# Edge phase reworked: running maximum carried from step to step, one-hot edge tiles built from a short iota and per-window bases, value buffers four deep

A Trainium2 kernel in raw Bass, reviewed for correctness before it was run.

## The reference

~~~python
import numpy as np
import jax
import jax.numpy as jnp
def _softmax(x, axis=-1):
    return jax.nn.softmax(x, axis=axis)
def _gelu(x):
    return jax.nn.gelu(x, approximate=True)
def _silu(x):
    return jax.nn.silu(x)
def _sigmoid(x):
    return jax.nn.sigmoid(x)
def _layernorm(x, axis=-1, eps=1e-05):
    m = jnp.mean(x, axis=axis, keepdims=True)
    v = jnp.var(x, axis=axis, keepdims=True)
    return (x - m) / jnp.sqrt(v + eps)
def _scatter_add(tgt, idx, src, axis=0):
    return tgt.at[idx].add(src)
def _segment_sum(src, seg, n):
    return jax.ops.segment_sum(src, seg, n)
kernel_name = 'mk_gnn_preln_d2_gnn_r8_94b1e1'
def setup_inputs(seed: int=0):
    np.random.seed(seed)
    _w = jnp.asarray
    def _rec_inputs():
        import jax
        import jax.numpy as jnp
        _gk = jax.random.key(seed)
        x = -0.0003713 + 1 * jax.random.normal(jax.random.fold_in(_gk, 1), (6250, 256), jnp.float32)
        src = jax.random.randint(jax.random.fold_in(_gk, 2), (200000,), 0, 6250, jnp.int32)
        dst = jnp.minimum((6250 * jax.random.uniform(jax.random.fold_in(_gk, 3), (200000,)) ** 2.0).astype(jnp.int32), 49999)
        _o = jnp.argsort(dst, stable=True)
        src = src[_o]
        dst = dst[_o]
        return (x, src, dst)
    x, src, dst = _rec_inputs()
    def _L0_gnn_setup():
        import jax, jax.numpy as jnp
        import numpy as np
        N, F, H, D = (6250, 256, 4, 64)
        E = 100000
        LN_EPS = 1e-05
        def _layernorm(x, g, b):
            mu = jnp.mean(x, axis=-1, keepdims=True)
            var = jnp.mean(jnp.square(x - mu), axis=-1, keepdims=True)
            return (x - mu) * jax.lax.rsqrt(var + LN_EPS) * g + b
        key = jax.random.key(seed)
        ks = jax.random.split(key, 12)
        s = 1.0 / np.sqrt(F)
        return {'feat': jax.random.normal(ks[0], (N, F), dtype=jnp.float32), 'src': jax.random.randint(ks[1], (E,), 0, N, dtype=jnp.int32), 'dst': jax.random.randint(ks[2], (E,), 0, N, dtype=jnp.int32), 'Wq': jax.random.uniform(ks[3], (F, H * D), jnp.float32, -s, s), 'Wk': jax.random.uniform(ks[4], (F, H * D), jnp.float32, -s, s), 'Wv': jax.random.uniform(ks[5], (F, H * D), jnp.float32, -s, s), 'ln_g': jnp.ones((F,), jnp.float32), 'ln_b': jnp.zeros((F,), jnp.float32), 'W1': jax.random.uniform(ks[6], (F, 4 * F), jnp.float32, -s, s), 'b1': jnp.zeros((4 * F,), jnp.float32), 'alpha': jnp.full((4 * F,), 0.25, jnp.float32), 'W2': jax.random.uniform(ks[7], (4 * F, F), jnp.float32, -s / 2.0, s / 2.0), 'b2': jnp.zeros((F,), jnp.float32)}
    _L0_gnn_all = _L0_gnn_setup()
    _L0_gnn_in = {k: v for k, v in _L0_gnn_all.items() if k in ('Wq', 'Wk', 'Wv', 'ln_g', 'ln_b', 'W1', 'b1', 'alpha', 'W2', 'b2')}
    del _L0_gnn_all
    def _L1_gnn_setup():
        import jax, jax.numpy as jnp
        import numpy as np
        N, IN_CH, HEADS, OUT_CH, E = (6250, 256, 4, 64, 100000)
        key = jax.random.key(seed)
        k1, k2, k3, k4, k5 = jax.random.split(key, 5)
        x = jax.random.normal(k1, (N, IN_CH), dtype=jnp.float32)
        edge_index = jax.random.randint(k2, (2, E), 0, N, dtype=jnp.int64)
        bw = float(np.sqrt(6.0 / (IN_CH + HEADS * OUT_CH)))
        ba = float(np.sqrt(6.0 / (HEADS + OUT_CH)))
        weight = jax.random.uniform(k3, (IN_CH, HEADS * OUT_CH), jnp.float32, -bw, bw)
        attn_l = jax.random.uniform(k4, (HEADS, OUT_CH), jnp.float32, -ba, ba)
        attn_r = jax.random.uniform(k5, (HEADS, OUT_CH), jnp.float32, -ba, ba)
        return {'x': x, 'edge_index': edge_index, 'weight': weight, 'attn_l': attn_l, 'attn_r': attn_r}
    _L1_gnn_all = _L1_gnn_setup()
    _L1_gnn_in = {k: v for k, v in _L1_gnn_all.items() if k in ('weight', 'attn_l', 'attn_r')}
    del _L1_gnn_all
    return {'x': x, 'src': src, 'dst': dst, 'L0_gnn_Wq': _L0_gnn_in['Wq'], 'L0_gnn_Wk': _L0_gnn_in['Wk'], 'L0_gnn_Wv': _L0_gnn_in['Wv'], 'L0_gnn_ln_g': _L0_gnn_in['ln_g'], 'L0_gnn_ln_b': _L0_gnn_in['ln_b'], 'L0_gnn_W1': _L0_gnn_in['W1'], 'L0_gnn_b1': _L0_gnn_in['b1'], 'L0_gnn_alpha': _L0_gnn_in['alpha'], 'L0_gnn_W2': _L0_gnn_in['W2'], 'L0_gnn_b2': _L0_gnn_in['b2'], 'L1_gnn_weight': _L1_gnn_in['weight'], 'L1_gnn_attn_l': _L1_gnn_in['attn_l'], 'L1_gnn_attn_r': _L1_gnn_in['attn_r']}
def reference(x, src, dst, L0_gnn_Wq, L0_gnn_Wk, L0_gnn_Wv, L0_gnn_ln_g, L0_gnn_ln_b, L0_gnn_W1, L0_gnn_b1, L0_gnn_alpha, L0_gnn_W2, L0_gnn_b2, L1_gnn_weight, L1_gnn_attn_l, L1_gnn_attn_r):
    import jax
    import jax.numpy as jnp
    def _L0_gnn_ref(feat, src, dst, Wq, Wk, Wv, ln_g, ln_b, W1, b1, alpha, W2, b2):
        import jax, jax.numpy as jnp
        import numpy as np
        N, F, H, D = (6250, 256, 4, 64)
        E = 100000
        LN_EPS = 1e-05
        def _layernorm(x, g, b):
            mu = jnp.mean(x, axis=-1, keepdims=True)
            var = jnp.mean(jnp.square(x - mu), axis=-1, keepdims=True)
            return (x - mu) * jax.lax.rsqrt(var + LN_EPS) * g + b
        feat_c = jax.lax.stop_gradient(feat)
        q = (feat @ Wq).reshape(N, H, D)
        k = (feat_c @ Wk).reshape(N, H, D)
        v = (feat_c @ Wv).reshape(N, H, D)
        e = jnp.einsum('ehd,ehd->eh', k[src], q[dst]) / jnp.sqrt(jnp.float32(H * D))
        emax = jax.ops.segment_max(e, dst, num_segments=N)
        ex = jnp.exp(e - emax[dst])
        denom = jax.ops.segment_sum(ex, dst, num_segments=N)
        a = ex / denom[dst]
        m = v[src] * a[..., None]
        ft2 = jax.ops.segment_sum(m, dst, num_segments=N).reshape(N, F)
        rst = ft2 + feat
        rst = _layernorm(rst, ln_g, ln_b)
        h = rst @ W1 + b1
        h = jnp.where(h > 0, h, alpha * h)
        ffn = h @ W2 + b2
        rst = _layernorm(rst + ffn, ln_g, ln_b)
        return rst
    def _L1_gnn_ref(x, edge_index, weight, attn_l, attn_r):
        import jax, jax.numpy as jnp
        import numpy as np
        N, IN_CH, HEADS, OUT_CH, E = (6250, 256, 4, 64, 100000)
        heads, out_ch = attn_l.shape
        n = x.shape[0]
        xt = jnp.matmul(x, weight).reshape(-1, heads, out_ch)
        row, col = (edge_index[0], edge_index[1])
        alpha_l = jnp.einsum('ehd,hd->eh', xt[row], attn_l)
        alpha_r = jnp.einsum('ehd,hd->eh', xt[col], attn_r)
        alpha = jax.nn.softmax(jax.nn.leaky_relu(alpha_l + alpha_r, 0.01), axis=1)
        tmp = jnp.einsum('nh,nhd->nd', alpha[:n], xt[col[:n]])
        out = jnp.broadcast_to(tmp[:, None, :], (n, heads, out_ch))
        return out.reshape(n, heads * out_ch)
    edge_index = jnp.stack([src, dst])
    h = jnp.maximum(_layernorm(x, axis=-1), 0.0)
    x = x + _L0_gnn_ref(h, src, dst, L0_gnn_Wq, L0_gnn_Wk, L0_gnn_Wv, L0_gnn_ln_g, L0_gnn_ln_b, L0_gnn_W1, L0_gnn_b1, L0_gnn_alpha, L0_gnn_W2, L0_gnn_b2)
    h = jnp.maximum(_layernorm(x, axis=-1), 0.0)
    x = x + _L1_gnn_ref(h, edge_index, L1_gnn_weight, L1_gnn_attn_l, L1_gnn_attn_r)
    return x
_drawn_inputs = setup_inputs
def setup_inputs(seed=0):
    import zlib
    import numpy as np
    out = dict(_drawn_inputs(seed))
    spreads = {'L0_gnn_ln_g': (1.0, 0.2),
     'L0_gnn_ln_b': (0.0, 0.1),
     'L0_gnn_b1': (0.0, 0.382),
     'L0_gnn_alpha': (0.25, 0.6),
     'L0_gnn_b2': (0.0, 0.1)}
    factors = {'L0_gnn_Wq': 8.0, 'L0_gnn_Wk': 8.0}
    for name, (base, spread) in spreads.items():
        noise = np.random.default_rng([zlib.crc32(name.encode()), seed]).standard_normal(out[name].shape)
        drawn = base * np.exp(spread * noise) if base else spread * noise
        out[name] = jnp.asarray(drawn.astype(out[name].dtype))
    for name, factor in factors.items():
        out[name] = (out[name] * factor).astype(out[name].dtype)
    return out
~~~

## The kernel before

This version passed the check below.

Parts that the change does not touch are left out, as marked.

~~~python
import concourse.bass as bass
from concourse import mybir
from contextlib import ExitStack
fp32 = mybir.dt.float32
i32 = mybir.dt.int32
ALU = mybir.AluOpType
ACT = mybir.ActivationFunctionType
AX = mybir.AxisListType.X
P = 128
N, F = 6250, 256
H, D = 4, 64
HID = 4 * F
E = 200000
NT = -(-N // P)
TAIL = N - (NT - 1) * P
NTE = NT + 1
G = 4
EG = G * P
NG = -(-E // EG)
NROW = NG * G
NCH = -(-NROW // P)
NS = NG + NT - 1
W = D + 1
U = 4
BIG = 1.0e30
PAD_DST = 8191
EPS = 1e-5
SCALE = 1.0 / 16.0
# ... lines 29 to 42 left out
def wait(eng, sem, value):
    if isinstance(value, int) and value <= 0:
        return
    eng.wait_ge(sem, value)
def bcast(ap, axis, n):
    shape = list(ap.shape)
    shape[axis] = n
    return ap.broadcast_to(shape)
def gnn_kernel(nc, x, src, dst, Wq, Wk, Wv, ln_g, ln_b, W1, b1, alpha, W2, b2, weight, attn_l, attn_r, out):
    kv_tab = nc.dram_tensor("kv_tab", (NT * P, 2 * F), fp32, kind="Internal").ap()
    h_tab = nc.dram_tensor("h_tab", (NT * P, F), fp32, kind="Internal").ap()
    xt_tab = nc.dram_tensor("xt_tab", (NT * P, F + H), fp32, kind="Internal").ap()
    al_tab = nc.dram_tensor("al_tab", (NT * P, H), fp32, kind="Internal").ap()
    dst_pad = nc.dram_tensor("dst_pad", (NROW * P,), i32, kind="Internal").ap()
    src_pad = nc.dram_tensor("src_pad", (NROW * P,), i32, kind="Internal").ap()
    flag_tab = nc.dram_tensor("flag_tab", (NROW, P), fp32, kind="Internal").ap()
    meta_tab = nc.dram_tensor("meta_tab", (P, NG * 3 * G), fp32, kind="Internal").ap()
    T = Names()
# ... lines 61 to 66 left out
    with ExitStack() as ctx:
        T.arena = ctx.enter_context(nc.sbuf_tensor("arena", [P, 52600], fp32))
        T.psum = ctx.enter_context(nc.psum_tensor("psum", [P, 8, 512], fp32))
        c = Names()
        at = 0
        def keep(shape, dt=fp32):
            nonlocal at
            size = 1
            for n in shape[1:]:
                size *= n
            at += size
            return carve(T.arena, at - size, shape, dt)
        c.acc = keep([P, NTE * H * W])
        c.ident = keep([P, P])
        c.win_nodes = keep([P, NS])
        c.nt_row = keep([1, NS + 1], i32)
        c.ea_row = keep([1, NS + 1], i32)
        c.iota_nodes = keep([P, NTE * P])
        c.base = at
        T.c = c
        schedule_phase(nc, T)
        feature_phase(nc, T)
        edge_phase(nc, T)
        node_phase(nc, T)
        output_phase(nc, T)
def schedule_phase(nc, T):
    c = T.c
    at = c.base
    dst_i = carve(T.arena, at, [P, NCH, P], i32); at += NCH * P
    src_i = carve(T.arena, at, [P, NCH, P], i32); at += NCH * P
    dst_f = carve(T.arena, at, [P, NCH, P]); at += NCH * P
    src_f = carve(T.arena, at, [P, NCH, P]); at += NCH * P
    start = carve(T.arena, at, [P, NCH, P]); at += NCH * P
    end = carve(T.arena, at, [P, NCH, P]); at += NCH * P
    meta = carve(T.arena, at, [P, NCH * P // G, 3 * G]); at += NCH * P * 3
    meta_i = meta.bitcast(i32)
    last = carve(T.arena, at, [NT - 1, NG, 3 * G]); at += NG * 3 * G
    less = carve(T.arena, at, [NT - 1, NG]); at += NG
    iota_row = c.iota_nodes[:, 0:P]
    part = carve(T.arena, at, [P, 1]); at += 1
    limit = carve(T.arena, at, [P, 1]); at += 1
    turn = carve(T.arena, at, [P, 1]); at += 1
    reach = carve(T.arena, at, [NT - 1, NS]); at += NS
    ones = carve(T.arena, at, [NT - 1, P]); at += P
    nt_f = carve(T.arena, at, [P, NS]); at += NS
    ea_f = carve(T.arena, at, [1, NS]); at += NS
    ps = T.psum
    full = E // P
# ... lines 115 to 117 left out
    with ExitStack() as ctx:
        def sem(name):
            return ctx.enter_context(nc.semaphore(name))
# ... lines 121 to 125 left out
        def _(sp):
            sp.wait_ge(pads_set, 2)
            for lst, tile in ((T.dst, dst_i), (T.src, src_i)):
                sp.dma_start(tile[:, 0:NCH - 1, :], lst[0:(NCH - 1) * P * P].rearrange("(c p f) -> p c f", p=P, f=P)).then_inc(edges_in, 16)
                sp.dma_start(tile[0:full_last, NCH - 1, :], lst[(NCH - 1) * P * P:full * P].rearrange("(p f) -> p f", f=P)).then_inc(edges_in, 16)
                sp.dma_start(tile[full_last:full_last + 1, NCH - 1, 0:rest], lst[full * P:E].unsqueeze(0)).then_inc(edges_in, 16)
            sp.wait_ge(edges_in, 6 * 16)
            sp.dma_start(T.dst_pad[0:(NCH - 1) * P * P].rearrange("(c p f) -> p c f", p=P, f=P), dst_i[:, 0:NCH - 1, :]).then_inc(padded_out, 16)
# ... lines 134 to 136 left out
            sp.dma_start(T.flag_tab[(NCH - 1) * P:NROW, :], start[0:rows_last, NCH - 1, :]).then_inc(flags_out, 16)
            sp.wait_ge(meta_built, 3 * NCH)
            sp.dma_start(T.meta_tab[:, :], meta[:, 0:NG, :].rearrange("p a b -> p (a b)")).then_inc(meta_out, 16)
            sp.wait_ge(meta_out, 16)
            sp.dma_start(last[:, :, :].rearrange("p a b -> p (a b)"), T.meta_tab[P - 1:P, :].broadcast_to([NT - 1, NG * 3 * G])).then_inc(last_in, 16)
            sp.wait_ge(padded_out, 32)
            sp.wait_ge(flags_out, 32)
        @block.gpsimd
        def _(pool):
            nc.gpsimd.iota(c.iota_nodes[:, :], pattern=[[1, NTE * P]], base=0, channel_multiplier=0,
                           allow_small_or_imprecise_dtypes=True).then_inc(iotas, 1)
            nc.gpsimd.iota(part[:, :], pattern=[[0, 1]], base=0, channel_multiplier=1,
                           allow_small_or_imprecise_dtypes=True).then_inc(iotas, 1)
        @block.vector
        def _(v):
            done = [0]
            def link(ins):
                done[0] += 1
                ins.then_inc(dve, 1)
# ... lines 156 to 161 left out
            v.wait_ge(iotas, 2)
            nc.vector.tensor_scalar(c.ident[:, :], iota_row, part[:, 0:1], None, ALU.is_equal).then_inc(consts, 1)
            link(nc.vector.tensor_scalar(limit[:, :], part[:, :], 1.0, float(P), ALU.add, ALU.mult))
            v.wait_ge(edges_in, 6 * 16)
            link(nc.vector.tensor_copy(dst_f[:, :, :], dst_i[:, :, :]))
            link(nc.vector.tensor_copy(src_f[:, :, :], src_i[:, :, :]))
            link(nc.vector.tensor_tensor(end[:, :, 0:P - 1], dst_f[:, :, 1:P], dst_f[:, :, 0:P - 1], ALU.not_equal))
            nc.vector.tensor_scalar(start[:, :, 1:P], end[:, :, 0:P - 1], -BIG, None, ALU.mult).then_inc(flags_set, 1)
            for k in range(NCH):
                v.wait_ge(transposed, k + 1)
                rows = slice(k * P // G, (k + 1) * P // G)
                bank = ps[:, k % 2, 0:3 * P].rearrange("p (w a t) -> p w a t", w=3, t=G)
                nc.vector.tensor_copy(meta_i[:, rows, 0:G], bank[:, 0]).then_inc(meta_built, 1)
                nc.vector.tensor_copy(meta[:, rows, G:2 * G], bank[:, 1]).then_inc(meta_built, 1)
                nc.vector.tensor_copy(meta[:, rows, 2 * G:3 * G], bank[:, 2]).then_inc(meta_built, 1)
            v.wait_ge(last_in, 16)
            link(nc.vector.tensor_scalar(less[:, :], last[:, :, 2 * G - 1], limit[0:NT - 1, 0:1], None, ALU.is_lt))
            link(nc.vector.tensor_reduce(turn[0:NT - 1, :], less[:, :], AX, ALU.add))
            link(nc.vector.tensor_scalar(turn[0:NT - 1, :], turn[0:NT - 1, :], part[0:NT - 1, 0:1], 1.0, ALU.add, ALU.add))
            nc.vector.tensor_scalar(reach[:, :], c.iota_nodes[0:NT - 1, 0:NS], turn[0:NT - 1, 0:1], None, ALU.is_ge).then_inc(reached, 1)
            v.wait_ge(nt_counted, 1)
            link(nc.vector.tensor_copy(nt_f[:, :], ps[:, 2, 0:NS]))
            link(nc.vector.tensor_scalar(c.win_nodes[:, :], nt_f[:, :], float(P), part[:, 0:1], ALU.mult, ALU.add))
            link(nc.vector.tensor_copy(c.nt_row[0:1, 0:NS], nt_f[0:1, :]))
            link(nc.vector.tensor_tensor(ea_f[:, :], c.iota_nodes[0:1, 0:NS], nt_f[0:1, :], ALU.subtract))
            link(nc.vector.tensor_copy(c.ea_row[0:1, 0:NS], ea_f[:, :]))
        @block.tensor
        def _(pe):
            pe.wait_ge(consts, 1)
            pe.wait_ge(flags_set, 1)
            for k in range(NCH):
                if k >= 2:
                    pe.wait_ge(meta_built, 3 * (k - 1))
                for w, tile in enumerate((src_f, dst_f, end)):
                    t = nc.tensor.transpose(ps[:, k % 2, w * P:(w + 1) * P], tile[:, k, :], c.ident[:, :])
                t.then_inc(transposed, 1)
            pe.wait_ge(reached, 1)
            nc.tensor.matmul(ps[:, 2, 0:NS], ones[:, :], reach[:, :], start=True, stop=True).then_inc(nt_counted, 1)
def feature_phase(nc, T):
    c = T.c
    at = c.base
    c.q = carve(T.arena, at, [P, NTE, F]); at += NTE * F
    wall = carve(T.arena, at, [P, 2, 3 * F]); at += 6 * F
# ... lines 205 to 214 left out
    X = c.acc[:, 0:NT * F].rearrange("p (t f) -> p t f", f=F)
    ps = T.psum
    LOADS = 4
    PER = (NT - 1) // LOADS
    with ExitStack() as ctx:
        def sem(name):
            return ctx.enter_context(nc.semaphore(name))
# ... lines 222 to 236 left out
        def _(sp):
# ... lines 238 to 244 left out
            def body(t, b, turn):
                sp.wait_ge(h_ready, t + 1)
                sp.dma_start(T.h_tab[bass.ds(t * P, P), :], hs[:, b, :]).then_inc(h_out[b], 16)
                sp.wait_ge(kv_ready, t + 1)
                rows = T.kv_tab[bass.ds(t * P, P), :]
                sp.dma_start(rows, kv[:, b, :]).then_inc(kv_out[b], 16)
            tiles(sp, body)
            for stored in (h_out, kv_out):
# ... lines 253 to 255 left out
        def _(v):
# ... lines 257 to 262 left out
            for k in range(LOADS):
                v.wait_ge(x_in[k], 16)
                with v.Fori(k * PER, (k + 1) * PER) as t:
                    nc.vector.bn_stats(stats[:, bass.ds(t, 1), :].rearrange("p a b -> p (a b)"),
                                       X[:, bass.ds(t, 1), :].rearrange("p a b -> p (a b)")).then_inc(normed, 1)
            v.wait_ge(x_in[LOADS], 16)
            nc.vector.bn_stats(stats[:, NT - 1, :], X[:, NT - 1, :]).then_inc(normed, 1)
# ... lines 270 to 276 left out
            link(nc.vector.scalar_tensor_tensor(var[:, :], var[:, :], 1.0 / F, half[:, :], ALU.mult, ALU.add))
            nc.vector.tensor_scalar(var[:, :], var[:, :], EPS, None, ALU.add).then_inc(var_ready, 1)
            v.wait_ge(std_ready, 1)
            link(nc.vector.reciprocal(rstd[:, :], std[:, :]))
            nc.vector.scalar_tensor_tensor(nmr[:, :], mean[:, :], -1.0, rstd[:, :], ALU.mult, ALU.mult).then_inc(norm_ready, 1)
            def body(t, b, turn):
                v.wait_ge(hT_ps, t + 1)
# ... lines 284 to 287 left out
                wait(v, kv_out[b], 16 * turn)
                nc.vector.tensor_copy(kv[:, b, :], ps[:, 4 + b, :]).then_inc(kv_ready, 1)
            tiles(v, body)
            v.wait_ge(h_ready, NT)
            nc.vector.memset(c.acc[:, :], 0.0).then_inc(acc_clear, 1)
        @block.scalar
        def _(act):
            act.wait_ge(var_ready, 1)
            nc.scalar.activation(std[:, :], var[:, :], ACT.Sqrt).then_inc(std_ready, 1)
            act.wait_ge(norm_ready, 1)
            def body(t, b, turn):
                wait(act, hT_ps, t - 1)
                wait(act, h_out[b], 16 * turn)
                nc.scalar.activation(hs[:, b, :], X[:, bass.ds(t, 1), :].rearrange("p a b -> p (a b)"), ACT.Relu,
                                     bias=nmr[:, bass.ds(t, 1)], scale=rstd[:, bass.ds(t, 1)]).then_inc(h_ready, 1)
                act.wait_ge(q_ps, t + 1)
                nc.scalar.activation(c.q[:, bass.ds(t, 1), :].rearrange("p a b -> p (a b)"), ps[:, 2 + b, 0:F],
                                     ACT.Copy, scale=SCALE).then_inc(q_ready, 1)
            tiles(act, body)
        @block.tensor
# ... lines 308 to 326 left out
def edge_phase(nc, T):
    c = T.c
    at = c.base + NTE * F
    def take(shape, dt=fp32):
        nonlocal at
# ... lines 332 to 334 left out
        at += size
        return carve(T.arena, at - size, shape, dt)
    kv = take([P, U, G * 2 * F]).rearrange("p u (g f) -> p u g f", g=G)
    nodes = take([P, U, EG], i32)
    hot_w = take([P, U, EG])
    hot_e = take([P, U, EG]).rearrange("p u (g w) -> p u g w", g=G)
    meta = take([P, U, 3 * G])
    flags = take([16, U, P])
    prod = take([P, G, F])
    pv = take([P, 2, G * H * W]).rearrange("p u (g h w) -> p u g h w", g=G, h=H)
    score = take([P, 2, G * H])
    runmax = take([16, P])
    ends = take([P, G, H + 1])
    absent = take([P, G])
    grpmax = take([P, G, H])
    newmax = take([P, H])
    fall = take([P, H])
    shift = take([P, G * H])
    decay = take([P, U, H])
    top = take([P, NTE * H]).rearrange("p (t h) -> p t h", h=H)
    assert at <= 52600, at
    ps = T.psum
    qe = [ps[:, 2 * b:2 * b + 2, :].rearrange("p b (g f) -> p (b g) f", f=F) for b in range(2)]
    sums = [ps[:, 4 + b, 0:H * W] for b in range(2)]
    scoreT = ps[0:16, 6, 0:P]
    endsT = ps[:, 6, P:P + 16]
    grp = ps[:, 7, 0:G * (H + 1)].rearrange("p (g k) -> p g k", g=G)
    ref = ps[:, 7, 64:64 + G * H]
    acc = c.acc.rearrange("p (t h w) -> p t h w", h=H, w=W)
    LAST = NS + 4
    with ExitStack() as ctx:
        def sem(name):
            return ctx.enter_context(nc.semaphore(name))
# ... lines 368 to 377 left out
        block = ctx.enter_context(nc.Block())
        def loop(eng, total, body, before=None):
            whole = total // U
            for i in range(U):
# ... lines 382 to 385 left out
            for i in range((whole - 1) * U, total):
                body(i, i % U, i // U, None)
        def load(eng, row, s):
            return eng.value_load(row[0:1, bass.ds(s, 1)] if not isinstance(s, int) else row[0:1, s:s + 1],
                                  min_val=0, max_val=NG - 1 if row is c.ea_row else NT - 1)
        @block.sync
        def _(sp):
            def body(s, u, turn, _):
                ea = load(sp, c.ea_row, s)
                wait(sp, ends_ready, s - U + 1)
                sp.dma_start(meta[:, u, :], T.meta_tab[:, bass.ds(ea * (3 * G), 3 * G)]).then_inc(meta_in[u], 16)
                wait(sp, hot_w_ready, s - U + 1)
                sp.dma_start(nodes[:, u, :], T.dst_pad[bass.ds(ea * EG, EG)].partition_broadcast(P)).then_inc(rows_in[u], 16)
                wait(sp, scan_ready, s - U + 1)
                for g in range(1):
                    fl = T.flag_tab[bass.ds(ea * G, G), :].unsqueeze(1).broadcast_to([G, H, P])
                    sp.dma_start(flags[:, u, :], fl).then_inc(rows_in[u], 16)
            loop(sp, NS, body)
        @block.gpsimd
        def _(pool):
            def body(s, u, turn, _):
                pool.wait_ge(meta_in[u], 16 * (turn + 1))
                wait(pool, pv_ready, s - U + 1)
                pool.sem_inc(gather_begins, 1)
                for g in range(G):
                    pool.indirect_dma_start(out=kv[:, u, g, :], out_offset=None, in_=T.kv_tab[:, :],
                                            in_offset=bass.IndirectOffsetOnAxis(ap=meta[:, u, g:g + 1].bitcast(i32), axis=0),
                                            ).then_inc(kv_in[u], 16)
            loop(pool, NS, body)
        @block.vector
        def _(v):
            links = 5
            def build_hot_w(s, u, turn):
                v.wait_ge(rows_in[u], 32 * (turn + 1))
                wait(v, ref_ready, s - U + 1)
                nc.vector.tensor_scalar(hot_w[:, u, :], nodes[:, u, :],
                                        c.win_nodes[:, bass.ds(s, 1)], None, ALU.is_equal).then_inc(hot_w_ready, 1)
            nc.vector.memset(top[:, :, :], -BIG).then_inc(top_set, 1)
            nts = {}
            def body(i, u, turn, _):
                if isinstance(i, int) or u == 0:
                    nts.clear()
                    for k in range(-4, 1 if isinstance(i, int) else U):
                        if not isinstance(i, int) or 0 <= i + k < NS:
                            nts[k] = load(v, c.nt_row, i + k)
                off = 0 if isinstance(i, int) else u
                one = isinstance(i, int)
                u1, t1 = (u - 1) % U, turn - (1 if u < 1 else 0)
                if one and i == 0:
                    for s in range(2):
                        build_hot_w(s, s, 0)
                if not one or 1 <= i <= NS:
                    v.wait_ge(endsT_ready, i)
                    wait(v, grp_ready, i - 1)
                    nc.vector.tensor_tensor(ends[:, :, 0:H], endsT.rearrange("p (g h) -> p g h", g=G),
                                            bcast(meta[:, u1, 2 * G:3 * G].unsqueeze(2), 2, H), ALU.mult)
                    nc.vector.tensor_copy(ends[:, :, H:H + 1], meta[:, u1, 2 * G:3 * G].unsqueeze(2)).then_inc(ends_ready, 1)
                if not one or i < NS:
                    v.wait_ge(qe_ready, i + 1)
                    v.wait_ge(kv_in[u], 64 * (turn + 1))
                    wait(v, score_ready, i)
                    nc.vector.tensor_tensor(prod[:, :, :], kv[:, u, :, 0:F], qe[u % 2], ALU.mult).then_inc(prod_ready, 1)
                fresh, flush = not one or 1 <= i <= NS, not one or i >= 4
                if flush:
                    v.wait_ge(sums_ready, i - 3)
                    v.wait_ge(decay_ready, i - 3)
                    wait(v, added, i - 4)
                def add_head(h):
                    if flush:
                        a = acc[:, bass.ds(nts[off - 4], 1), h, :].rearrange("p a w -> p (a w)")
                        m = nc.vector.scalar_tensor_tensor(a, a, decay[:, u, h:h + 1], sums[u % 2][:, h * W:(h + 1) * W], ALU.mult, ALU.add)
                        if h == H - 1:
                            m.then_inc(added, 1)
                if fresh:
                    v.wait_ge(grp_ready, i)
                    n0 = links * (i - 1)
                    nc.vector.tensor_scalar(absent[:, :], grp[:, :, H], 1.0, BIG, ALU.subtract, ALU.mult).then_inc(max_link, 1)
                add_head(0)
                if fresh:
                    v.wait_ge(max_link, n0 + 1)
                    nc.vector.tensor_tensor(grpmax[:, :, :], grp[:, :, 0:H], bcast(absent[:, :].unsqueeze(2), 2, H), ALU.add).then_inc(max_link, 1)
                add_head(1)
                if fresh:
                    v.wait_ge(max_link, n0 + 2)
                    wait(v, ref_ready, i - 1)
                    wait(v, decay_ready, i - 1)
                    nc.vector.tensor_reduce(newmax[:, :], grpmax[:, :, :].rearrange("p g h -> p h g"), AX, ALU.max).then_inc(max_link, 1)
                add_head(2)
                if fresh:
                    v.wait_ge(max_link, n0 + 3)
                    wait(v, max_ready, i - 1)
                    old = top[:, bass.ds(nts[off - 1], 1), :].rearrange("p a h -> p (a h)")
                    nc.vector.tensor_tensor(newmax[:, :], newmax[:, :], old, ALU.max).then_inc(max_link, 1)
                add_head(3)
                if fresh:
                    v.wait_ge(max_link, n0 + 4)
                    nc.vector.tensor_tensor(fall[:, :], old, newmax[:, :], ALU.subtract).then_inc(max_link, 1)
                    v.wait_ge(max_link, n0 + 5)
                    nc.vector.tensor_tensor(old, newmax[:, :], newmax[:, :], ALU.max).then_inc(max_ready, 1)
                if not one or i < NS:
                    v.wait_ge(prod_ready, i + 1)
                    nc.vector.tensor_reduce(score[:, u % 2, :], prod[:, :, :].rearrange("p g (h d) -> p (g h) d", h=H), AX, ALU.add).then_inc(score_ready, 1)
                if not one or 1 <= i <= NS:
                    v.wait_ge(ref_ready, i)
                    wait(v, p_ready, i - 1)
                    nc.vector.tensor_tensor(shift[:, :], score[:, (u + 1) % 2, :], ref, ALU.subtract).then_inc(shift_ready, 1)
                if not one or i < NS:
                    wait(v, sums_ready, i - U + 1)
                    wn = c.iota_nodes[:, bass.ds(nts[off] * P, P)].unsqueeze(1)
                    nc.vector.tensor_tensor(hot_e[:, u, :, :], bcast(wn, 1, G), bcast(meta[:, u, G:2 * G].unsqueeze(2), 2, P),
                                            ALU.is_equal).then_inc(hot_e_ready, 1)
                    v.wait_ge(scoreT_ready, i + 1)
                    wait(v, endsT_ready, i)
                    nc.vector.tensor_tensor_scan(runmax[:, :], flags[:, u, :], scoreT, -BIG, ALU.add, ALU.max).then_inc(scan_ready, 1)
                if not one or i + 2 < NS:
                    build_hot_w(i + 2, (u + 2) % U, turn + (1 if u >= 2 else 0))
            v.wait_ge(top_set, 1)
            loop(v, LAST, body)
        @block.scalar
        def _(act):
            def body(s, u, turn, _):
                b = u % 2
                act.wait_ge(shift_ready, s + 1)
                wait(act, sums_ready, s - 1)
                nc.scalar.activation(pv[:, b, :, :, D:W].rearrange("p g h w -> p (g h w)"), shift[:, :], ACT.Exp).then_inc(p_ready, 1)
                act.wait_ge(max_ready, s + 1)
                wait(act, added, s - U + 1)
                nc.scalar.activation(decay[:, u, :], fall[:, :], ACT.Exp).then_inc(decay_ready, 1)
                act.wait_ge(p_ready, s + 1)
                for g in range(G):
                    for h in range(H):
                        m = nc.scalar.activation(pv[:, b, g, h, 0:D], kv[:, u, g, F + h * D:F + (h + 1) * D], ACT.Copy,
                                                 scale=pv[:, b, g, h, D:W])
                m.then_inc(pv_ready, 1)
            loop(act, NS, body)
        @block.tensor
        def _(pe):
            nts = {}
            def queries(s, u, window):
                pe.wait_ge(hot_w_ready, s + 1)
                wait(pe, prod_ready, s - 1)
                qw = c.q[:, bass.ds(window, 1), :].rearrange("p a f -> p (a f)")
                for g in range(G):
                    m = nc.tensor.matmul(qe[u % 2][:, g, :], hot_w[:, u, g * P:(g + 1) * P], qw, start=True, stop=True)
                m.then_inc(qe_ready, 1)
            def body(i, u, turn, _):
                one = isinstance(i, int)
                u1, u3 = (u - 1) % U, (u - 3) % U
                if one and i == 0:
                    queries(0, 0, load(pe, c.nt_row, 0))
                if not one or 1 <= i <= NS:
                    pe.wait_ge(ends_ready, i)
                    pe.wait_ge(hot_e_ready, i)
                    wait(pe, max_ready, i - 1)
                    for g in range(G):
                        m = nc.tensor.matmul(grp[:, g, :], hot_e[:, u1, g, :], ends[:, g, :], start=True, stop=True)
                    m.then_inc(grp_ready, 1)
                if not one or i + 1 < NS:
                    queries(i + 1, (u + 1) % U, load(pe, c.nt_row, i + 1))
                if not one or 1 <= i <= NS:
                    pe.wait_ge(max_ready, i)
                    wait(pe, shift_ready, i - 1)
                    for g in range(G):
                        m = nc.tensor.matmul(ref[:, g * H:(g + 1) * H], hot_w[:, u1, g * P:(g + 1) * P], newmax[:, :], start=True, stop=True)
                    m.then_inc(ref_ready, 1)
                if not one or i < NS:
                    pe.wait_ge(score_ready, i + 1)
                    wait(pe, scan_ready, i)
                    nc.tensor.transpose(scoreT, score[:, u % 2, :], c.ident[:, :]).then_inc(scoreT_ready, 1)
                def sum_tiles(tiles):
                    for g in tiles:
                        m = nc.tensor.matmul(sums[(u + 1) % 2], hot_e[:, u3, g, :], pv[:, (u + 1) % 2, g, :, :].rearrange("p h w -> p (h w)"),
                                             start=(g == 0), stop=(g == G - 1))
                        if g == G - 1:
                            m.then_inc(sums_ready, 1)
                due = not one or 3 <= i < NS + 3
                if due:
                    pe.wait_ge(pv_ready, i - 2)
                    wait(pe, added, i - 4)
                    sum_tiles(range(0, G // 2))
                if not one or i < NS:
                    pe.wait_ge(scan_ready, i + 1)
                    wait(pe, ends_ready, i)
                    pe.sem_inc(turn_begins, 1)
                    nc.tensor.transpose(endsT, runmax[:, :], c.ident[0:16, 0:16]).then_inc(endsT_ready, 1)
                if due:
                    sum_tiles(range(G // 2, G))
            loop(pe, LAST, body)
def node_phase(nc, T):
# ... lines 575 to 583 left out
    KF, KH = F // P, HID // P
# ... lines 585 to 615 left out
    LINKS_A, LINKS_C, LINKS_D = 7, 8, 3
    def tile_of(view, t):
        return view[:, bass.ds(t, 1), :].rearrange("p a f -> p (a f)")
    with ExitStack() as ctx:
        def sem(name):
            return ctx.enter_context(nc.semaphore(name))
# ... lines 622 to 644 left out
        def _(sp):
            for tile, src in ((w1, T.W1.rearrange("(k p) n -> p k n", p=P)), (w2, T.W2.rearrange("(k p) n -> p k n", p=P)),
# ... lines 647 to 650 left out
                              (b1, T.b1.rearrange("(k p) -> p k", p=P)), (slope, T.alpha.rearrange("(k p) -> p k", p=P))):
                sp.dma_start(tile, src, allow_slow_non_contiguous=True).then_inc(w_in, 16)
            def load_h(t, b):
                sp.dma_start(hin[:, b, :], T.h_tab[bass.ds(t * P, P), :]).then_inc(h_in[b], 16)
            def load_x(t, b):
                if isinstance(t, int) and t == NT - 1:
                    sp.dma_start(xin[0:TAIL, b, :], T.x[t * P:N, :]).then_inc(x_in[b], 16)
                else:
                    sp.dma_start(xin[:, b, :], T.x[bass.ds(t * P, P), :]).then_inc(x_in[b], 16)
            load_h(0, 0)
            load_h(1, 1)
            sp.dma_start(c.edge_src, T.src[0:NT * P].rearrange("(t p) -> p t", p=P), allow_slow_non_contiguous=True).then_inc(idx_in, 16)
            sp.dma_start(c.edge_dst, T.dst[0:NT * P].rearrange("(t p) -> p t", p=P), allow_slow_non_contiguous=True).then_inc(idx_in, 16)
            def body(i, b, turn):
                if inner(i, 0, NT - 2):
# ... lines 666 to 674 left out
            def store(t, b):
                sp.dma_start(T.xt_tab[bass.ds(t * P, P), :], xt[:, b, 0:F + H]).then_inc(xt_out[b], 16)
                sp.dma_start(T.al_tab[bass.ds(t * P, P), :], xt[:, b, F + H:F + 2 * H]).then_inc(xt_out[b], 16)
            loop(sp, body)
            sp.wait_ge(xt_ready, NT)
# ... lines 680 to 684 left out
        def _(v):
# ... lines 686 to 703 left out
            def stats(link, src, st, mv, var_sem):
                link(nc.vector.bn_stats(st, src))
                v.sem_inc(stats_begun, 1)
                link(nc.vector.bn_aggr(mv, st))
                nc.vector.tensor_scalar(mv[:, 1:2], mv[:, 1:2], EPS, None, ALU.add).then_inc(var_sem, 1)
            def first_a(t, b, turn):
                link = chain(chA, LINKS_A, t)
# ... lines 711 to 719 left out
            def second_a(link, t, b):
# ... lines 721 to 724 left out
                wait(v, rstT_mm, t - 1)
                nc.vector.tensor_tensor(rst[:, b, :], r, shift, ALU.add).then_inc(rst_ready, 1)
            def first_c(t, b):
                link = chain(chC, LINKS_C, t)
# ... lines 729 to 733 left out
            def second_c(link, t, b, turn):
# ... lines 735 to 740 left out
                x2 = accF[:, bass.ds(t, 1), 0:F].rearrange("p a f -> p (a f)")
                nc.vector.tensor_tensor(x2, y, xin[:, b, :], ALU.add).then_inc(x2_ready, 1)
                v.wait_ge(x2_ready, t + 1)
                v.sem_inc(x_used, 1)
# ... lines 745 to 747 left out
            def last_c(link, t, b):
# ... lines 749 to 751 left out
                x2 = accF[:, bass.ds(t, 1), 0:F].rearrange("p a f -> p (a f)")
                nc.vector.tensor_scalar(z, x2, mvD[:, 0:1], sdD[:, 0:1], ALU.subtract, ALU.mult).then_inc(h2_ready, 1)
            link = first_a(0, 0, 0)
            second_a(link, 0, 0)
            def body(i, b, turn):
# ... lines 757 to 767 left out
                if inner(i, 0, NT):
                    wait(v, ffn_mm, i)
                    for k in range(KH):
                        v.wait_ge(halves, KH * i + k + 1)
                        nc.vector.scalar_tensor_tensor(hid[:, k, :], below[:, k, :], slope[:, k:k + 1], above[:, k, :],
                                                       ALU.mult, ALU.add).then_inc(hid_ready, 1)
                if inner(i, 1, NT + 1):
                    ld = second_c(lc, i - 1, b1_, t1)
                    last_c(ld, i - 1, b1_)
            loop(v, body)
        @block.scalar
        def _(act):
            def root(var_sem, mv, sd, ok, t):
                act.wait_ge(var_sem, t + 1)
                nc.scalar.activation(sd, mv[:, 1:2], ACT.Sqrt).then_inc(ok, 1)
            root(varA, mvA, sdA, sdA_ok, 0)
            act.wait_ge(setup, 4 * KF + 1)
            def body(i, b, turn):
                if inner(i, 0, NT - 1):
# ... lines 787 to 789 left out
                if inner(i, 0, NT):
                    for k in range(KH):
                        act.wait_ge(hid_mm, 2 * i + 1 + k // (KH // 2))
                        if k == 0:
                            wait(act, hid_ready, KH * i)
                        nc.scalar.activation(above[:, k, :], hid_ps[:, k, :], ACT.Relu, bias=b1[:, k:k + 1])
                        nc.scalar.activation(below[:, k, :], hid_ps[:, k, :], ACT.Relu, bias=b1n[:, k:k + 1], scale=-1.0).then_inc(halves, 1)
                if inner(i, 1, NT + 1):
                    root(varD, mvD, sdD, sdD_ok, i - 1)
                    act.wait_ge(h2T_mm, i)
                    wait(act, xt_mm, i - 1)
                    nc.scalar.activation(h2T.rearrange("p k n -> p (k n)"), h2T_ps, ACT.Relu).then_inc(h2T_ready, 1)
                    act.wait_ge(xt_mm, i)
                    wait(act, xt_out[1 - b], 32 * (turn - (1 - b)))
                    nc.scalar.copy(xt[:, 1 - b, :], xt_ps).then_inc(xt_ready, 1)
            loop(act, body)
# ... lines 806 to 842 left out
def output_phase(nc, T):
# ... lines 844 to 852 left out
    PER, LINKS = 7, 10
    PARTS = NT // PER
    with ExitStack() as ctx:
        def sem(name):
            return ctx.enter_context(nc.semaphore(name))
# ... lines 858 to 861 left out
        def _(pool):
            for t in range(NT):
                for tab, tile, ids in ((T.al_tab, al[:, t, :], c.edge_src), (T.xt_tab, xg[:, t, :], c.edge_dst)):
                    pool.indirect_dma_start(out=tile, out_offset=None, in_=tab[:, :],
                                            in_offset=bass.IndirectOffsetOnAxis(ap=ids[:, t:t + 1], axis=0)).then_inc(rows_in[t // PER], 16)
        @block.vector
        def _(v):
# ... lines 869 to 873 left out
            for k in range(PARTS):
# ... lines 875 to 879 left out
                link(nc.vector.tensor_reduce(m, s, AX, ALU.max))
                nc.vector.tensor_tensor(s, s, bcast(m.unsqueeze(2), 2, H), ALU.subtract).then_inc(shifted, 1)
                v.wait_ge(powered, k + 1)
                link(nc.vector.tensor_reduce(m, s, AX, ALU.add))
# ... lines 884 to 889 left out
                o = accF[:, ts, 0:F].rearrange("p t (h d) -> p t h d", h=H)
                nc.vector.tensor_tensor(o, o, bcast(mixed[:, ts, :].unsqueeze(2), 2, H), ALU.add).then_inc(part_ready, 1)
        @block.scalar
        def _(act):
            for k in range(PARTS):
                s = sc[:, k * PER:(k + 1) * PER, :]
                act.wait_ge(shifted, k + 1)
                nc.scalar.activation(s, s, ACT.Exp).then_inc(powered, 1)
        @block.sync
        def _(sp):
# ... lines 900 to 905 left out
_INS = ['x', 'src', 'dst', 'L0_gnn_Wq', 'L0_gnn_Wk', 'L0_gnn_Wv', 'L0_gnn_ln_g', 'L0_gnn_ln_b', 'L0_gnn_W1', 'L0_gnn_b1',
        'L0_gnn_alpha', 'L0_gnn_W2', 'L0_gnn_b2', 'L1_gnn_weight', 'L1_gnn_attn_l', 'L1_gnn_attn_r']
def kernel(**inputs):
# ... lines 909 to 914 left out
    for name in _INS:
        a = _np.ascontiguousarray(inputs[name])
        arrays[f"in_{name}"] = a
        args.append(nc.dram_tensor(f"in_{name}", a.shape, _mybir.dt.from_np(a.dtype), kind="ExternalInput").ap())
    args.append(nc.dram_tensor("out_0", (N, F), fp32, kind="ExternalOutput").ap())
# ... lines 920 to 923 left out
~~~

## The change

The per-tile table of running maxima is replaced by a two-slot `newmax` carried from one schedule step to the next. A precomputed `win_new` penalty of -2·BIG resets it whenever the destination window advances. The 6400-column node iota shrinks to 512 columns plus a per-step `win_base`, so `hot_e` is built by four `tensor_scalar` instructions and the vector engine needs one register load per step instead of a batch. `pv` gets U slots so that ScalarE need not wait for recent sums, and the chain that produces the maximum becomes one instruction shorter.

~~~diff
--- before.py
+++ after.py
@@ -80,9 +80,11 @@
         c.ident = keep([P, P])
         c.win_nodes = keep([P, NS])
         c.nt_row = keep([1, NS + 1], i32)
         c.ea_row = keep([1, NS + 1], i32)
-        c.iota_nodes = keep([P, NTE * P])
+        c.win_base = keep([P, NS])
+        c.win_new = keep([P, NS])
+        c.iota = keep([P, EG])
         c.base = at
         T.c = c
         schedule_phase(nc, T)
         feature_phase(nc, T)
@@ -101,9 +103,9 @@
     meta = carve(T.arena, at, [P, NCH * P // G, 3 * G]); at += NCH * P * 3
     meta_i = meta.bitcast(i32)
     last = carve(T.arena, at, [NT - 1, NG, 3 * G]); at += NG * 3 * G
     less = carve(T.arena, at, [NT - 1, NG]); at += NG
-    iota_row = c.iota_nodes[:, 0:P]
+    iota_row = c.iota[:, 0:P]
     part = carve(T.arena, at, [P, 1]); at += 1
     limit = carve(T.arena, at, [P, 1]); at += 1
     turn = carve(T.arena, at, [P, 1]); at += 1
     reach = carve(T.arena, at, [NT - 1, NS]); at += NS
@@ -142,9 +144,9 @@
             sp.wait_ge(padded_out, 32)
             sp.wait_ge(flags_out, 32)
         @block.gpsimd
         def _(pool):
-            nc.gpsimd.iota(c.iota_nodes[:, :], pattern=[[1, NTE * P]], base=0, channel_multiplier=0,
+            nc.gpsimd.iota(c.iota[:, :], pattern=[[1, EG]], base=0, channel_multiplier=0,
                            allow_small_or_imprecise_dtypes=True).then_inc(iotas, 1)
             nc.gpsimd.iota(part[:, :], pattern=[[0, 1]], base=0, channel_multiplier=1,
                            allow_small_or_imprecise_dtypes=True).then_inc(iotas, 1)
         @block.vector
@@ -177,14 +179,18 @@
             v.wait_ge(last_in, 16)
             link(nc.vector.tensor_scalar(less[:, :], last[:, :, 2 * G - 1], limit[0:NT - 1, 0:1], None, ALU.is_lt))
             link(nc.vector.tensor_reduce(turn[0:NT - 1, :], less[:, :], AX, ALU.add))
             link(nc.vector.tensor_scalar(turn[0:NT - 1, :], turn[0:NT - 1, :], part[0:NT - 1, 0:1], 1.0, ALU.add, ALU.add))
-            nc.vector.tensor_scalar(reach[:, :], c.iota_nodes[0:NT - 1, 0:NS], turn[0:NT - 1, 0:1], None, ALU.is_ge).then_inc(reached, 1)
+            nc.vector.tensor_scalar(reach[:, :], c.iota[0:NT - 1, 0:NS], turn[0:NT - 1, 0:1], None, ALU.is_ge).then_inc(reached, 1)
             v.wait_ge(nt_counted, 1)
             link(nc.vector.tensor_copy(nt_f[:, :], ps[:, 2, 0:NS]))
+            link(nc.vector.tensor_scalar(c.win_base[:, :], nt_f[:, :], float(P), None, ALU.mult))
+            link(nc.vector.memset(c.win_new[:, 0:1], 0.0))
+            link(nc.vector.tensor_tensor(c.win_new[:, 1:NS], nt_f[:, 1:NS], nt_f[:, 0:NS - 1], ALU.not_equal))
+            link(nc.vector.tensor_scalar(c.win_new[:, 1:NS], c.win_new[:, 1:NS], -2.0 * BIG, None, ALU.mult))
             link(nc.vector.tensor_scalar(c.win_nodes[:, :], nt_f[:, :], float(P), part[:, 0:1], ALU.mult, ALU.add))
             link(nc.vector.tensor_copy(c.nt_row[0:1, 0:NS], nt_f[0:1, :]))
-            link(nc.vector.tensor_tensor(ea_f[:, :], c.iota_nodes[0:1, 0:NS], nt_f[0:1, :], ALU.subtract))
+            link(nc.vector.tensor_tensor(ea_f[:, :], c.iota[0:1, 0:NS], nt_f[0:1, :], ALU.subtract))
             link(nc.vector.tensor_copy(c.ea_row[0:1, 0:NS], ea_f[:, :]))
         @block.tensor
         def _(pe):
             pe.wait_ge(consts, 1)
@@ -340,19 +346,19 @@
     hot_e = take([P, U, EG]).rearrange("p u (g w) -> p u g w", g=G)
     meta = take([P, U, 3 * G])
     flags = take([16, U, P])
     prod = take([P, G, F])
-    pv = take([P, 2, G * H * W]).rearrange("p u (g h w) -> p u g h w", g=G, h=H)
+    pv = take([P, U, G * H * W]).rearrange("p u (g h w) -> p u g h w", g=G, h=H)
     score = take([P, 2, G * H])
     runmax = take([16, P])
     ends = take([P, G, H + 1])
     absent = take([P, G])
     grpmax = take([P, G, H])
-    newmax = take([P, H])
+    topmax = take([P, H])
+    newmax = take([P, 2, H])
     fall = take([P, H])
     shift = take([P, G * H])
     decay = take([P, U, H])
-    top = take([P, NTE * H]).rearrange("p (t h) -> p t h", h=H)
     assert at <= 52600, at
     ps = T.psum
     qe = [ps[:, 2 * b:2 * b + 2, :].rearrange("p b (g f) -> p (b g) f", f=F) for b in range(2)]
     sums = [ps[:, 4 + b, 0:H * W] for b in range(2)]
@@ -413,23 +419,16 @@
                                             ).then_inc(kv_in[u], 16)
             loop(pool, NS, body)
         @block.vector
         def _(v):
-            links = 5
+            links = 4
             def build_hot_w(s, u, turn):
                 v.wait_ge(rows_in[u], 32 * (turn + 1))
                 wait(v, ref_ready, s - U + 1)
                 nc.vector.tensor_scalar(hot_w[:, u, :], nodes[:, u, :],
                                         c.win_nodes[:, bass.ds(s, 1)], None, ALU.is_equal).then_inc(hot_w_ready, 1)
-            nc.vector.memset(top[:, :, :], -BIG).then_inc(top_set, 1)
-            nts = {}
+            nc.vector.memset(newmax[:, :, :], -BIG).then_inc(top_set, 1)
             def body(i, u, turn, _):
-                if isinstance(i, int) or u == 0:
-                    nts.clear()
-                    for k in range(-4, 1 if isinstance(i, int) else U):
-                        if not isinstance(i, int) or 0 <= i + k < NS:
-                            nts[k] = load(v, c.nt_row, i + k)
-                off = 0 if isinstance(i, int) else u
                 one = isinstance(i, int)
                 u1, t1 = (u - 1) % U, turn - (1 if u < 1 else 0)
                 if one and i == 0:
                     for s in range(2):
@@ -444,16 +443,17 @@
                     v.wait_ge(qe_ready, i + 1)
                     v.wait_ge(kv_in[u], 64 * (turn + 1))
                     wait(v, score_ready, i)
                     nc.vector.tensor_tensor(prod[:, :, :], kv[:, u, :, 0:F], qe[u % 2], ALU.mult).then_inc(prod_ready, 1)
+                window = load(v, c.nt_row, i - 4) if not one or i >= 4 else None
                 fresh, flush = not one or 1 <= i <= NS, not one or i >= 4
                 if flush:
                     v.wait_ge(sums_ready, i - 3)
                     v.wait_ge(decay_ready, i - 3)
                     wait(v, added, i - 4)
                 def add_head(h):
                     if flush:
-                        a = acc[:, bass.ds(nts[off - 4], 1), h, :].rearrange("p a w -> p (a w)")
+                        a = acc[:, bass.ds(window, 1), h, :].rearrange("p a w -> p (a w)")
                         m = nc.vector.scalar_tensor_tensor(a, a, decay[:, u, h:h + 1], sums[u % 2][:, h * W:(h + 1) * W], ALU.mult, ALU.add)
                         if h == H - 1:
                             m.then_inc(added, 1)
                 if fresh:
@@ -466,23 +466,21 @@
                     nc.vector.tensor_tensor(grpmax[:, :, :], grp[:, :, 0:H], bcast(absent[:, :].unsqueeze(2), 2, H), ALU.add).then_inc(max_link, 1)
                 add_head(1)
                 if fresh:
                     v.wait_ge(max_link, n0 + 2)
-                    wait(v, ref_ready, i - 1)
-                    wait(v, decay_ready, i - 1)
-                    nc.vector.tensor_reduce(newmax[:, :], grpmax[:, :, :].rearrange("p g h -> p h g"), AX, ALU.max).then_inc(max_link, 1)
+                    nc.vector.tensor_reduce(topmax[:, :], grpmax[:, :, :].rearrange("p g h -> p h g"), AX, ALU.max).then_inc(max_link, 1)
                 add_head(2)
                 if fresh:
                     v.wait_ge(max_link, n0 + 3)
-                    wait(v, max_ready, i - 1)
-                    old = top[:, bass.ds(nts[off - 1], 1), :].rearrange("p a h -> p (a h)")
-                    nc.vector.tensor_tensor(newmax[:, :], newmax[:, :], old, ALU.max).then_inc(max_link, 1)
+                    wait(v, ref_ready, i - 2)
+                    now, before = newmax[:, (u + 1) % 2, :], newmax[:, u % 2, :]
+                    new = c.win_new[:, bass.ds(i - 1, 1)]
+                    nc.vector.scalar_tensor_tensor(now, before, new, topmax[:, :], ALU.add, ALU.max).then_inc(max_link, 1)
                 add_head(3)
                 if fresh:
                     v.wait_ge(max_link, n0 + 4)
-                    nc.vector.tensor_tensor(fall[:, :], old, newmax[:, :], ALU.subtract).then_inc(max_link, 1)
-                    v.wait_ge(max_link, n0 + 5)
-                    nc.vector.tensor_tensor(old, newmax[:, :], newmax[:, :], ALU.max).then_inc(max_ready, 1)
+                    wait(v, decay_ready, i - 1)
+                    nc.vector.scalar_tensor_tensor(fall[:, :], before, new, now, ALU.add, ALU.subtract).then_inc(max_ready, 1)
                 if not one or i < NS:
                     v.wait_ge(prod_ready, i + 1)
                     nc.vector.tensor_reduce(score[:, u % 2, :], prod[:, :, :].rearrange("p g (h d) -> p (g h) d", h=H), AX, ALU.add).then_inc(score_ready, 1)
                 if not one or 1 <= i <= NS:
@@ -490,11 +488,12 @@
                     wait(v, p_ready, i - 1)
                     nc.vector.tensor_tensor(shift[:, :], score[:, (u + 1) % 2, :], ref, ALU.subtract).then_inc(shift_ready, 1)
                 if not one or i < NS:
                     wait(v, sums_ready, i - U + 1)
-                    wn = c.iota_nodes[:, bass.ds(nts[off] * P, P)].unsqueeze(1)
-                    nc.vector.tensor_tensor(hot_e[:, u, :, :], bcast(wn, 1, G), bcast(meta[:, u, G:2 * G].unsqueeze(2), 2, P),
-                                            ALU.is_equal).then_inc(hot_e_ready, 1)
+                    for g in range(G):
+                        m = nc.vector.tensor_scalar(hot_e[:, u, g, :], c.iota[:, 0:P], c.win_base[:, bass.ds(i, 1)],
+                                                    meta[:, u, G + g:G + g + 1], ALU.add, ALU.is_equal)
+                    m.then_inc(hot_e_ready, 1)
                     v.wait_ge(scoreT_ready, i + 1)
                     wait(v, endsT_ready, i)
                     nc.vector.tensor_tensor_scan(runmax[:, :], flags[:, u, :], scoreT, -BIG, ALU.add, ALU.max).then_inc(scan_ready, 1)
                 if not one or i + 2 < NS:
@@ -503,20 +502,19 @@
             loop(v, LAST, body)
         @block.scalar
         def _(act):
             def body(s, u, turn, _):
-                b = u % 2
                 act.wait_ge(shift_ready, s + 1)
-                wait(act, sums_ready, s - 1)
-                nc.scalar.activation(pv[:, b, :, :, D:W].rearrange("p g h w -> p (g h w)"), shift[:, :], ACT.Exp).then_inc(p_ready, 1)
+                wait(act, sums_ready, s - U + 1)
+                nc.scalar.activation(pv[:, u, :, :, D:W].rearrange("p g h w -> p (g h w)"), shift[:, :], ACT.Exp).then_inc(p_ready, 1)
                 act.wait_ge(max_ready, s + 1)
                 wait(act, added, s - U + 1)
                 nc.scalar.activation(decay[:, u, :], fall[:, :], ACT.Exp).then_inc(decay_ready, 1)
                 act.wait_ge(p_ready, s + 1)
                 for g in range(G):
                     for h in range(H):
-                        m = nc.scalar.activation(pv[:, b, g, h, 0:D], kv[:, u, g, F + h * D:F + (h + 1) * D], ACT.Copy,
-                                                 scale=pv[:, b, g, h, D:W])
+                        m = nc.scalar.activation(pv[:, u, g, h, 0:D], kv[:, u, g, F + h * D:F + (h + 1) * D], ACT.Copy,
+                                                 scale=pv[:, u, g, h, D:W])
                 m.then_inc(pv_ready, 1)
             loop(act, NS, body)
         @block.tensor
         def _(pe):
@@ -545,17 +543,17 @@
                 if not one or 1 <= i <= NS:
                     pe.wait_ge(max_ready, i)
                     wait(pe, shift_ready, i - 1)
                     for g in range(G):
-                        m = nc.tensor.matmul(ref[:, g * H:(g + 1) * H], hot_w[:, u1, g * P:(g + 1) * P], newmax[:, :], start=True, stop=True)
+                        m = nc.tensor.matmul(ref[:, g * H:(g + 1) * H], hot_w[:, u1, g * P:(g + 1) * P], newmax[:, (u + 1) % 2, :], start=True, stop=True)
                     m.then_inc(ref_ready, 1)
                 if not one or i < NS:
                     pe.wait_ge(score_ready, i + 1)
                     wait(pe, scan_ready, i)
                     nc.tensor.transpose(scoreT, score[:, u % 2, :], c.ident[:, :]).then_inc(scoreT_ready, 1)
                 def sum_tiles(tiles):
                     for g in tiles:
-                        m = nc.tensor.matmul(sums[(u + 1) % 2], hot_e[:, u3, g, :], pv[:, (u + 1) % 2, g, :, :].rearrange("p h w -> p (h w)"),
+                        m = nc.tensor.matmul(sums[(u + 1) % 2], hot_e[:, u3, g, :], pv[:, u3, g, :, :].rearrange("p h w -> p (h w)"),
                                              start=(g == 0), stop=(g == G - 1))
                         if g == G - 1:
                             m.then_inc(sums_ready, 1)
                 due = not one or 3 <= i < NS + 3
~~~

## The check

The check is the build for the chip, then a run in the instruction-level simulator with its race detector on. The run must end, and the outputs must be finite and agree with the reference within bounds. The ways it can end:

A. it passes
B. a data race: two accesses to the same memory (SBUF, PSUM or DRAM) that nothing orders, a PSUM bank conflict among them
C. a semaphore race: a wait that different increments can meet, or an increment or clear that is not ordered with a wait and can change what the wait sees
D. deadlock or hang: instructions wait on each other for ever, whether the build finds the cycle, the simulator stops, or the run times out
E. NaN or inf turns up in an output or on the way
F. wrong values: finite, but they differ from the reference by more than the check allows
G. a read of memory that was never written or still holds another tile's data, or an access out of bounds
H. the build refuses the kernel: no space, an operand or instruction that the hardware rules do not allow, or a check of the builder such as low-precision accumulation
I. the chip stops the program with an error

## The review, before the run

Sizes: NT=49, NG=391, NS=439, EG=512, U=4, LAST=443. The rolled loop covers i=4..435 on vector and tensor; the rest is peeled.

**Carried maximum, the riskiest part.** The reset is right only if each window occupies consecutive steps. `turn` is `less + part + 1`, strictly increasing in the tile, so `nt` never falls and rises by at most one. `nt[0]` is 0, which matches `win_new[:, 0:1] = 0`.
- New window: `before + new` is about -2e30 or -3e30, while `topmax` is at least -1e30, so `now` equals `topmax`. `fall` is about -1e30 or lower and `decay` is 0. The window's accumulator is still zero from the memset, so 0·0 + sums is correct.
- Same window: `new` is ±0 and `before` is exact. An absent node gives fall 0 and decay 1, on a zero accumulator if no earlier step of the window had it.
- `newmax` never goes below -1e30, so the `ref` matmul sees the same range as before. Nothing approaches fp32 overflow.

**Parity.** Iteration i handles s=i-1. `now` is slot (i+1)%2 = s%2 and `before` is the other slot. The `ref` matmul reads `newmax[:, (u + 1) % 2, :]`, the same slot. Both slots are set to -BIG and `top_set` is awaited.

**Link counts.** `max_link` is raised by absent, grpmax, topmax and now: four, matching `links = 4`. The waits n0+1 to n0+4 each name the producer needed. `fall` raises `max_ready` once per step.

**Reuse of small buffers.**
- `now` overwrites step s-2's value. PE's reader is covered by `wait(v, ref_ready, i - 2)`. The previous `fall`, which read that slot, is covered by `grp_ready` i, since PE first waits for `max_ready` i-1.
- `topmax` has only vector readers; the n0+2 wait implies the previous step's link 4.
- `fall` is read by ScalarE; `wait(v, decay_ready, i - 1)` now stands directly before the write.

**`pv`, four slots.** ScalarE writes slot s%4 after `wait(act, sums_ready, s - U + 1)`, so sums of s-4 are complete. PE reads `pv[:, u3]` with u3=(i-3)%4 for s=i-3, after `pv_ready` i-2. The relaxed wait exposes nothing else: `decay` is guarded by `added`, `shift` by `p_ready`, the sums banks by `wait(pe, added, i - 4)`.

**`hot_e`.** (iota + 128·nt) == dst is exact in fp32. `meta[:, u, G + g]` is the destination column for group g. Only the last of four writes increments, and vector completion is in order; `ends` already relies on that. The old reader is covered by `sums_ready` i-3. The refill of `meta` still waits for `ends_ready`, later in vector order.

**Window register.** `load(v, c.nt_row, i - 4)` matches the flushed step; indices stay in 0..438. There are fewer loads than before.

**PSUM.** Bank 7: `max_ready` still follows both reads of `grp`, and the next `grp` waits for `ends_ready`. Banks 4/5 alternate, with PE and vector on opposite parities unless `added` orders them. Bank 6 and the query banks keep their handshakes. This meets the Trainium skill's PSUM page, which asks for ordering by bank and quadrant.

**Deadlock.** `fall` at iteration i needs ScalarE's step i-2. That needs `shift_ready` i-1, `max_ready` i-1, `sums_ready` i-5 and `added` i-5, all from earlier iterations. The removed waits only loosen the graph.

**Space and shapes.** c.base drops from 20847 to 15837; the edge phase ends near 49k of 52600 words. Schedule's iota reads reach column 439 of 512. `win_base` and `win_new` lie below c.base, and the phase's `link` chain covers their construction.

**Build.** Two pointer scalars of one dtype are legal on VectorE, as the VectorE page of the Trainium skill states. Register-addressed scalars already occur in `build_hot_w`. All operands of the new two-input instructions start at partition 0.

Least trust: `scalar_tensor_tensor(now, before, new, ...)` with its register-addressed scalar and alternating slots. The numbers above close it. The remaining doubt is unseen code that might still name `iota_nodes`.

A 89%, B 4%, C 1%, D 1%, E 1%, F 2%, G 0.5%, H 1%, I 0.5%.

Forecast: A

## The result

The version passed the check.

## Which parts matter

Each of these was run through the same check:

- the change without its part at lines 354 to 431 (from `top = take([P, NTE * H]).rearrange("p (t h) -> p t h", h=H)`) of the kernel before: read memory that it had not written, or went out of bounds ("RuntimeError: Attempt to read data for sbuf tensor arena (id: 6) accessed memory that's uninitialized")
- the change without its part at lines 507 to 557 (from `b = u % 2`) of the kernel before: was refused by the build ("AssertionError: matmul output free dimension mismatch: expected 8 (rhs free dimension), but got 4 /   line 520, in edge_phase: @block.tensor /   line 572, in _: loop(pe, LAST, body)")

## Why

The version passed, so the orderings below held in the simulator with its race detector on. Two runs with a part left out bear on two points. The rest is a trace of the code.

**First read of the carried maximum.** At i=1 (u=1), `now` is slot 0 and `before` is slot 1 of `newmax`, and no step has written slot 1 yet. Only `nc.vector.memset(newmax[:, :, :], -BIG)` fills it, and `v.wait_ge(top_set, 1)` precedes the loop. The change without the part that begins at `top = take(...)` has no such memset. It stopped with an uninitialised read in `arena`. The message names no instruction, so `before` as the reader is an inference.

**Link counts.** That same left-out version also kept `links = 5`. At i=1 the base n0 is 0, and four increments meet the waits for 1 to 4. At i=2 the base would be 5, and the first wait asks for 6 when only 4+1=5 increments precede it, so the vector engine would wait on itself. The uninitialised read came first, so this hang is not run. With `links = 4` the waits match absent, grpmax, topmax and `now`.

**Slots of `newmax`.** Iteration i writes slot (i+1)%2, and the tensor engine reads `newmax[:, (u + 1) % 2, :]`, which is the same slot. The earlier tensor read of that slot is closed by `wait(v, ref_ready, i - 2)`. The vector engine has in any case already passed the wait for `shift` in the previous iteration, where `v.wait_ge(ref_ready, i)` asks for the count that is i-1 here. The change without the part from `b = u % 2` left the old `newmax[:, :]` in the matmul. The build refused it: "expected 8 (rhs free dimension), but got 4". Taking the other slot would have kept the shape and used the wrong maximum (not run).

**The reset.** `turn` grows strictly with the tile, so a window is a run of consecutive steps and is never revisited. At a new window, `before` plus -2·BIG is at most about -2e30. `topmax` is at least -1e30, so it wins the maximum. `fall` is about -1e30 or lower, so `decay` is 0, and it meets an accumulator that is still zero. The index `bass.ds(i - 1, 1)` matters: with i instead, the last step of a window would get decay 0 and wipe the sums of its earlier steps (not run).

**One-hot tiles.** The largest value of iota plus base is 127+128·48=6271, exact in fp32, and `PAD_DST` 8191 never matches it. The old tile is released by `wait(v, sums_ready, i - U + 1)`: count i-3 means the sums of step i-4, the slot's last user, are done. The schedule phase reads 439 iota columns of 512.

**`pv`.** ScalarE fills slot s%4 after `sums_ready` s-3, so step s-4 has been summed. The tensor engine reads slot (i-3)%4 after `pv_ready` i-2, which covers step i-3.

**What is not settled.** The second left-out version kept the old two-slot indexing of `pv` on both engines, but the build refused it for `newmax`, so it never ran. No run therefore shows that the deeper `pv` is needed, nor that its ordering would fail if altered. The size of the -2·BIG constant and each single wait were not varied. The bodies of `link` and of the rolled loop are partly left out. No times are shown, so no gain is established.

## On a chip

The reset gives Exp inputs near -1e30 to -3e30 and needs a finite result, which multiplies an accumulator that is still zero; the argument above takes the result as zero. The page "ScalarE: Activation LUTs" of the Trainium skill gives −Inf→0 and says exp is "~0 far negative", but it shows no measurement at these values. No chip run is shown, so that, the Exp error in `decay` and in the weights, and the speed remain open.

## The review in hindsight

The forecast of A was right. The step that decided it was to follow the carried maximum by slot parity and count: "Iteration i handles s=i-1. `now` is slot (i+1)%2 = s%2", then four links against four waits, and then the argument that windows are consecutive, so that one reset per window is enough. It also recorded that both slots are set to -BIG before the loop, the point that the uninitialised read of the first left-out run bears out, by inference, for slot 1.

Its remaining doubt, unseen code that might still name `iota_nodes`, is closed by the build succeeding. The review has no real flaw. It could have said that only slot 1 is read before it is written, and that the `ref_ready` wait at i-2 is already implied by the wait for `shift` in the previous iteration.

## What to carry to other kernels

When a table is replaced by a value carried between steps, find the first read and name the instruction that fills that slot; here, leaving out the part with the memset gave an uninitialised read. When a buffer gains a slot dimension, visit every reader on every engine: a matmul left at the old indexing was refused by the build for its shape, but a wrong slot of the right shape would not meet that check. When a chain of semaphore links gets shorter, recount the per-step base as well as the waits.
